# A change to a kernel

A Trainium2 kernel in Tile. Each change is traced through the code before it is run; then its result is given, and at the end why.

## The inputs

The reference program's inputs, by name, type and shape:

~~~text
x: float32 [8, 512, 32, 32]
L0_conv_Wq: float32 [512, 512]
L0_conv_bq: float32 [512]
L0_conv_Wk: float32 [512, 512]
L0_conv_bk: float32 [512]
L0_conv_Wv: float32 [512, 512]
L0_conv_bv: float32 [512]
L0_conv_Wp: float32 [512, 512]
L0_conv_bp: float32 [512]
L1_conv_g_w: float32 [256, 512]
L1_conv_g_b: float32 [256]
L1_conv_theta_w: float32 [256, 512]
L1_conv_theta_b: float32 [256]
L1_conv_phi_w: float32 [256, 512]
L1_conv_phi_b: float32 [256]
L1_conv_W_w: float32 [512, 256]
L1_conv_W_b: float32 [512]
L1_conv_gamma: float32 [512]
L1_conv_beta: float32 [512]
~~~

## The kernel

This version passes the check below.

~~~python
from contextlib import ExitStack
import concourse.bass as bass
import concourse.tile as tile
from concourse import mybir
from concourse.masks import make_identity
from concourse._compat import with_exitstack
F32 = mybir.dt.float32
I32 = mybir.dt.int32
AF = mybir.ActivationFunctionType
ALU = mybir.AluOpType
AX = mybir.AxisListType
PSUM = bass.MemoryType.PSUM
DRAM = bass.MemoryType.DRAM
P = 128
HEADS = 8
EPS = 1e-5
BOUND = 60.0
def attention_nonlocal_kernel(tc: tile.TileContext, a: dict, out: bass.AP):
    sound = unshifted(tc, a, out)
    with tc.If(sound < P):
        shifted(tc, a, out)
@with_exitstack
def unshifted(ctx: ExitStack, tc: tile.TileContext, a: dict, out: bass.AP):
    nc = tc.nc
    B, C, H, W = a["x"].shape
    N = H * W
    CC = C // P
    NB = N // P
    NH = N // 512
    D = C // HEADS
    NPAIR = HEADS // 2
    CI = a["WgT"].shape[1]
    IC = CI // P
    KEEP = 2
    RUN = 4
    LEAD = 128
    const = ctx.enter_context(tc.tile_pool(name="const", bufs=1))
    xp = ctx.enter_context(tc.tile_pool(name="xp", bufs=KEEP))
    big = ctx.enter_context(tc.tile_pool(name="big", bufs=3))
    psS = ctx.enter_context(tc.tile_pool(name="psS", bufs=3, space=PSUM))
    psO = ctx.enter_context(tc.tile_pool(name="psO", bufs=2, space=PSUM))
    dram = ctx.enter_context(tc.tile_pool(name="dram", bufs=1, space=DRAM))
    small = ctx.enter_context(tc.tile_pool(name="small", bufs=4))
    att_ctx = ExitStack()
    att = att_ctx.enter_context(tc.tile_pool(name="att", bufs=1))
    w2 = att_ctx.enter_context(tc.tile_pool(name="w2", bufs=2))
    we = att_ctx.enter_context(tc.tile_pool(name="we", bufs=9))
    x_v = a["x"].rearrange("b (cc p) h w -> b p cc (h w)", p=P)
    out_v = out.rearrange("b (cc p) h w -> b p cc (h w)", p=P)
    def pe(ins):
        tc.keep_in_program_order(ins)
    def load_x(b):
        t = xp.tile([P, CC, N], F32, tag="x", name=f"x_{b}")
        for cc in range(CC):
            nc.sync.dma_start(t[:, cc, :], x_v[b, :, cc, :])
        return t
    def load_w(pool, name):
        k, m = a[name].shape
        t = pool.tile([P, k // P, m], F32, tag=name, name=name)
        for c in range(k // P):
            nc.scalar.dma_start(t[:, c, :], a[name][c * P:(c + 1) * P, :])
        return t
    def load_col(name):
        t = const.tile(list(a[name].shape), F32, tag=name, name=name)
        nc.scalar.dma_start(t, a[name])
        return t
    wv = load_w(att, "WvT")
    x_next = load_x(0)
    bv_b = att.tile([P, 1, C], F32, tag="bv_b", name="bv_b")
    nc.sync.dma_start(bv_b[:, 0, :], a["bv"].partition_broadcast(P))
    wq, wk = load_w(att, "WqT"), load_w(att, "WkT")
    bq, bk, bp, gb, wb = (load_col(n) for n in ("bq", "bk", "bp", "gb", "Wb"))
    gamma, beta = load_col("gamma"), load_col("beta")
    wp = load_w(const, "WpT")
    tpb = const.tile([P, 1, 2 * CI], F32, tag="tpb", name="tpb")
    nc.sync.dma_start(tpb[:, 0, :CI], a["theta_b"].partition_broadcast(P))
    nc.sync.dma_start(tpb[:, 0, CI:], a["phi_b"].partition_broadcast(P))
    wtp = const.tile([P, CC, 2 * CI], F32, tag="wtp", name="wtp")
    nc.scalar.dma_start(wtp[:, :, :CI], a["WthetaT"].rearrange("(c p) f -> p c f", p=P))
    nc.scalar.dma_start(wtp[:, :, CI:], a["WphiT"].rearrange("(c p) f -> p c f", p=P))
    wg, ww = load_w(const, "WgT"), load_w(const, "WwT")
    ones = const.tile([P, D], F32, tag="ones", name="ones")
    nc.vector.memset(ones, 1.0)
    eps = const.tile([P, 1], F32, tag="eps", name="eps")
    nc.vector.memset(eps, EPS)
    stats = const.tile([P, CC, B * NH, 6], F32, tag="stats", name="stats")
    heads = const.tile([P, P], F32, tag="heads", name="heads")
    nc.vector.memset(heads, 0.0)
    for j in range(2):
        nc.vector.memset(heads[j * D:(j + 1) * D, j * D:(j + 1) * D], 1.0)
    gates = const.tile([P, B * NPAIR], F32, tag="gates", name="gates")
    spill = [dram.tile([P, CC, N], F32, tag=f"spill{b}", name=f"spill{b}") for b in range(B - KEEP)]
    def product(name, pieces):
        ps = psS.tile([P, 2, 512], F32, tag="s", name=name)
        for h, pairs in enumerate(pieces):
            for i, (l, r) in enumerate(pairs):
                pe(nc.tensor.matmul(ps[:, h, :], l, r, start=(i == 0), stop=(i == len(pairs) - 1)))
        return ps
    def halves(t):
        return t.rearrange("p (h n) -> p h n", h=NH)
    def values(b, xt, v, blocks):
        for i in blocks:
            ps = product(f"pv_{b}_{i}", [
                [(xt[:, c, j * P:(j + 1) * P], wv[:, c, :]) for c in range(CC)] for j in (2 * i, 2 * i + 1)])
            nc.vector.tensor_tensor(v[:, 2 * i:2 * i + 2, :], ps, bv_b.to_broadcast([P, 2, C]), ALU.add)
    def queries_keys(b, xt, p):
        q = w2.tile([P, N], F32, tag="q", name=f"q_{b}_{p}")
        k = w2.tile([P, N], F32, tag="k", name=f"k_{b}_{p}")
        co = slice(p * P, (p + 1) * P)
        def of(w):
            return [[(w[:, c, co], xt[:, c, h * 512:(h + 1) * 512]) for c in range(CC)] for h in range(NH)]
        ps = product(f"pk_{b}_{p}", of(wk))
        nc.scalar.activation(halves(k), ps, AF.Identity, bias=bk[:, p:p + 1])
        ps = product(f"pq_{b}_{p}", of(wq))
        nc.vector.tensor_scalar(halves(q), ps, bq[:, p:p + 1], float(D) ** -0.5, ALU.add, ALU.mult)
        peak = []
        for i, t in enumerate((k, q)):
            peak.append(small.tile([P, 1], F32, tag="peak", name=f"peak_{b}_{p}_{i}"))
            nc.vector.tensor_reduce(peak[i], t, AX.X, ALU.max, apply_absolute_value=True)
        nc.vector.tensor_tensor(peak[0], peak[0], peak[1], ALU.mult)
        return q, k, peak[0]
    def bound_scores(b, p, q, k, peak):
        ps = psS.tile([P, 2, 512], F32, tag="s", name=f"bound_{b}_{p}")
        pe(nc.tensor.matmul(ps[:, 0, :1], heads, peak, start=True, stop=True))
        gate = gates[:, b * NPAIR + p:b * NPAIR + p + 1]
        nc.vector.tensor_scalar(gate, ps[:, 0, :1], BOUND, 1.0, ALU.is_le, ALU.mult)
        nc.gpsimd.tensor_scalar(q, q, gate, 1.0, ALU.mult, ALU.mult)
    def attention(b, xt, v, qk, before_last):
        o = big.tile([P, CC, N], F32, tag="big", name=f"o_{b}")
        steps = [(p, h, m) for p in range(NPAIR) for h in range(NH) for m in range(NB)]
        runs = [steps[i:i + RUN] for i in range(0, len(steps), RUN)]
        es, accs, sums = {}, {}, {}
        def scores(run):
            for p, h, m in run:
                q, k, _ = qk[p]
                ps = psS.tile([P, 2, 512], F32, tag="s", name=f"ps_{b}_{p}_{h}_{m}")
                for j in range(2):
                    r = slice(j * D, (j + 1) * D)
                    pe(nc.tensor.matmul(ps[:, j, :], k[r, m * P:(m + 1) * P], q[r, h * 512:(h + 1) * 512],
                                        start=True, stop=True))
                e = we.tile([P, 2, 512], F32, tag="e", name=f"e_{b}_{p}_{h}_{m}")
                nc.scalar.activation(e, ps, AF.Exp)
                es[p, h, m] = e
                if m == 1:
                    accs[p, h] = w2.tile([P, 2, 512], F32, tag="acc", name=f"acc_{b}_{p}_{h}")
                    nc.vector.tensor_tensor(accs[p, h], es[p, h, 0], e, ALU.add)
                elif m > 1:
                    nc.vector.tensor_tensor(accs[p, h], accs[p, h], e, ALU.add)
        def columns(ps, lhsT, rhs, start, stop, lead):
            for j in range(2):
                to, l, r = ps[j * D:(j + 1) * D, :], lhsT(j), rhs(j)
                if lead and j == 0:
                    pe(nc.tensor.matmul(to[:, :LEAD], l, r[:, :LEAD], start=start, stop=False, skip_group_check=True))
                    pe(nc.tensor.matmul(to[:, LEAD:], l, r[:, LEAD:], start=False, stop=stop, skip_group_check=True))
                else:
                    pe(nc.tensor.matmul(to, l, r, start=start, stop=stop, skip_group_check=True))
        def normalize(p, h, lead):
            s = slice(h * 512, (h + 1) * 512)
            ps = psO.tile([P, 512], F32, tag="o", name=f"psum_{b}_{p}_{h}")
            acc = accs.pop((p, h))
            columns(ps, lambda j: ones, lambda j: acc[:, j, :], True, True, lead)
            ri = w2.tile([P, 512], F32, tag="ri", name=f"ri_{b}_{p}_{h}")
            nc.vector.reciprocal(ri, ps)
            nc.vector.tensor_tensor(o[:, p, s], o[:, p, s], ri, ALU.mult)
        def weighted(run, due):
            lead = True
            if due:
                normalize(*due.pop(), True)
                lead = False
            for p, h, m in run:
                if m == 0:
                    sums[p, h] = psO.tile([P, 512], F32, tag="o", name=f"po_{b}_{p}_{h}")
                ps, e = sums[p, h], es.pop((p, h, m))
                columns(ps, lambda j: v[:, m, (2 * p + j) * D:(2 * p + j + 1) * D], lambda j: e[:, j, :],
                        m == 0, m == NB - 1, lead)
                lead = False
                if m == NB - 1:
                    nc.scalar.copy(o[:, p, h * 512:(h + 1) * 512], sums.pop((p, h)))
                    due.append((p, h))
        due = []
        for i, run in enumerate(runs):
            scores(run)
            p = run[0][0]
            if i % 4 == 3 and p + 1 < NPAIR:
                bound_scores(b, p + 1, *qk[p + 1])
            if i:
                weighted(runs[i - 1], due)
            if i % 4 == 2 and p + 1 < NPAIR:
                qk[p + 1] = queries_keys(b, xt, p + 1)
        before_last()
        weighted(runs[-1], due)
        normalize(*due.pop(), False)
        return o
    def project(b, xt, o, after_first):
        for oc in range(CC):
            if oc == 1:
                after_first()
            ps = product(f"pp_{b}_{oc}", [
                [(wp[:, c, oc * P:(oc + 1) * P], o[:, c, h * 512:(h + 1) * 512]) for c in range(CC)]
                for h in range(NH)])
            nc.vector.scalar_tensor_tensor(
                halves(xt[:, oc, :]), ps, bp[:, oc:oc + 1], halves(xt[:, oc, :]), ALU.add, ALU.add)
    def nonlocal_(b, xt, fill):
        tp = big.tile([P, NB, 2 * CI], F32, tag="big", name=f"tp_{b}")
        for i in range(NB // 2):
            ps = product(f"ptp_{b}_{i}", [
                [(xt[:, c, j * P:(j + 1) * P], wtp[:, c, :]) for c in range(CC)] for j in (2 * i, 2 * i + 1)])
            nc.vector.tensor_tensor(tp[:, 2 * i:2 * i + 2, :], ps, tpb.to_broadcast([P, 2, 2 * CI]), ALU.add)
        g = []
        for d in range(IC):
            ps = product(f"pg_{b}_{d}", [
                [(wg[:, c, d * P:(d + 1) * P], xt[:, c, h * 512:(h + 1) * 512]) for c in range(CC)]
                for h in range(NH)])
            g.append(w2.tile([P, N], F32, tag="qk"[d], name=f"g_{b}_{d}"))
            nc.scalar.activation(halves(g[d]), ps, AF.Identity, bias=gb[:, d:d + 1])
        f = w2.tile([P, IC, CI], F32, tag="ri", name=f"f_{b}")
        ps = psS.tile([P, 2, 512], F32, tag="s", name=f"pf_{b}")
        for c in range(IC):
            for i in range(NB):
                pe(nc.tensor.matmul(ps[:, c, :CI], tp[:, i, c * P:(c + 1) * P], tp[:, i, CI:],
                                    start=(i == 0), stop=(i == NB - 1)))
        nc.scalar.mul(f, ps[:, :, :CI], 1.0 / N)
        fill(0)
        wf = w2.tile([P, IC, C], F32, tag="acc", name=f"wf_{b}")
        ps = product(f"pwf_{b}", [
            [(f[:, c, d * P:(d + 1) * P], ww[:, c, :]) for c in range(IC)] for d in range(IC)])
        nc.scalar.copy(wf, ps)
        fill(1)
        for oc in range(CC):
            ps = product(f"pz_{b}_{oc}", [
                [(wf[:, d, oc * P:(oc + 1) * P], g[d][:, h * 512:(h + 1) * 512]) for d in range(IC)]
                for h in range(NH)])
            nc.vector.scalar_tensor_tensor(
                halves(xt[:, oc, :]), ps, wb[:, oc:oc + 1], halves(xt[:, oc, :]), ALU.add, ALU.add)
            for h in range(NH):
                nc.vector.bn_stats(stats[:, oc, b * NH + h, :], xt[:, oc, h * 512:(h + 1) * 512])
            if b < B - KEEP:
                nc.sync.dma_start(spill[b][:, oc, :], xt[:, oc, :])
    def reload(b, pool, tag):
        t = pool.tile([P, CC, N], F32, tag=tag, name=f"z_{b}")
        for cc in range(CC):
            nc.sync.dma_start(t[:, cc, :], spill[b][:, cc, :])
        return t
    z = {}
    xt = x_next
    v = big.tile([P, NB, C], F32, tag="big", name="v_0")
    values(0, xt, v, range(NB // 2))
    qk = {0: queries_keys(0, xt, 0)}
    bound_scores(0, 0, *qk[0])
    for b in range(B):
        last = b == B - 1
        if not last:
            x_next = load_x(b + 1)
        v_next = []
        def before_last():
            if not last:
                v_next.append(big.tile([P, NB, C], F32, tag="big", name=f"v_{b + 1}"))
                values(b + 1, x_next, v_next[0], range(2))
        o = attention(b, xt, v, qk, before_last)
        if last:
            att_ctx.close()
            w2 = ctx.enter_context(tc.tile_pool(name="w2e", bufs=2))
            zp = ctx.enter_context(tc.tile_pool(name="zp", bufs=4))
            for i in range(4):
                z[i] = reload(i, zp, "z")
            z[4] = reload(4, big, "big")
        else:
            qk = {0: queries_keys(b + 1, x_next, 0)}
        def fill(i):
            if not last:
                values(b + 1, x_next, v_next[0], [2 + i])
        def after_first():
            if not last:
                bound_scores(b + 1, 0, *qk[0])
        project(b, xt, o, after_first)
        nonlocal_(b, xt, fill)
        if b >= B - KEEP:
            z[b] = xt
        xt = x_next
        v = v_next[0] if v_next else None
    z[5] = reload(5, big, "big")
    good = const.tile([P, 1], F32, tag="good", name="good")
    nc.vector.tensor_reduce(good, gates, AX.X, ALU.min)
    ps = psO.tile([P, 512], F32, tag="o", name="count")
    pe(nc.tensor.matmul(ps[:D, :1], ones, good, start=True, stop=True))
    count = const.tile([1, 1], I32, tag="count", name="count_i")
    nc.vector.tensor_copy(count, ps[:1, :1])
    sound = nc.values_load(count, min_val=0, max_val=P)
    mv = const.tile([P, CC, 2], F32, tag="mv", name="mv")
    for cc in range(CC):
        nc.vector.bn_aggr(mv[:, cc, :], stats[:, cc, :, :].rearrange("p s k -> p (s k)"))
    rstd = const.tile([P, CC], F32, tag="rstd", name="rstd")
    nc.scalar.activation(rstd, mv[:, :, 1], AF.Sqrt, bias=eps)
    nc.vector.reciprocal(rstd, rstd)
    gs = const.tile([P, CC], F32, tag="gs", name="gs")
    nc.vector.tensor_tensor(gs, rstd, gamma, ALU.mult)
    for b in sorted(z, reverse=True):
        for cc in range(CC):
            t = z[b][:, cc, :]
            nc.vector.tensor_scalar(t, t, mv[:, cc, 0:1], gs[:, cc:cc + 1], ALU.subtract, ALU.mult)
            nc.scalar.activation(t, t, AF.Identity, bias=beta[:, cc:cc + 1])
            nc.sync.dma_start(out_v[b, :, cc, :], t)
    return sound
@with_exitstack
def shifted(ctx: ExitStack, tc: tile.TileContext, a: dict, out: bass.AP):
    nc = tc.nc
    B, C, H, W = a["x"].shape
    N = H * W
    CC, NB, NH, D = C // P, N // P, N // 512, C // HEADS
    CI = a["WgT"].shape[1]
    IC = CI // P
    const = ctx.enter_context(tc.tile_pool(name="gconst", bufs=1))
    work = ctx.enter_context(tc.tile_pool(name="gwork", bufs=1))
    two = ctx.enter_context(tc.tile_pool(name="gtwo", bufs=2))
    ps2 = ctx.enter_context(tc.tile_pool(name="gps2", bufs=2, space=PSUM))
    ps1 = ctx.enter_context(tc.tile_pool(name="gps1", bufs=2, space=PSUM))
    dram = ctx.enter_context(tc.tile_pool(name="gdram", bufs=1, space=DRAM))
    x_v = a["x"].rearrange("b (cc p) h w -> b p cc (h w)", p=P)
    out_v = out.rearrange("b (cc p) h w -> b p cc (h w)", p=P)
    def load_w(name):
        k, m = a[name].shape
        t = const.tile([P, k // P, m], F32, tag=name, name=f"g_{name}")
        nc.sync.dma_start(t, a[name].rearrange("(c p) f -> p c f", p=P))
        return t
    def load_col(name):
        t = const.tile(list(a[name].shape), F32, tag=name, name=f"g_{name}")
        nc.sync.dma_start(t, a[name])
        return t
    def load_row(name):
        t = const.tile([P, a[name].shape[0]], F32, tag=name, name=f"g_{name}")
        nc.sync.dma_start(t, a[name].partition_broadcast(P))
        return t
    wq, wk, wv, wp, wth, wph, wg, ww = (
        load_w(n) for n in ("WqT", "WkT", "WvT", "WpT", "WthetaT", "WphiT", "WgT", "WwT"))
    bq, bk, bp, gb, wb, gamma, beta = (load_col(n) for n in ("bq", "bk", "bp", "gb", "Wb", "gamma", "beta"))
    bv, thb, phb = (load_row(n) for n in ("bv", "theta_b", "phi_b"))
    ident = const.tile([P, P], F32, tag="ident", name="g_ident")
    make_identity(nc, ident)
    eps = const.tile([P, 1], F32, tag="eps", name="g_eps")
    nc.vector.memset(eps, EPS)
    stats_d = dram.tile([B, P, CC, NH, 6], F32, tag="stats", name="g_stats")
    def mm(n, pairs, name):
        ps = ps1.tile([P, 512], F32, tag="mm", name=name)
        for i, (l, r) in enumerate(pairs):
            nc.tensor.matmul(ps[:, :n], l, r, start=(i == 0), stop=(i == len(pairs) - 1))
        return ps[:, :n]
    def image(b):
        xt = work.tile([P, CC, N], F32, tag="x", name="g_x")
        nc.sync.dma_start(xt, x_v[bass.ds(b, 1)].rearrange("b p cc n -> p (b cc) n"))
        v = work.tile([P, NB, C], F32, tag="v", name="g_v")
        o = work.tile([P, CC, N], F32, tag="o", name="g_o")
        for i in range(NB):
            ps = mm(C, [(xt[:, c, i * P:(i + 1) * P], wv[:, c, :]) for c in range(CC)], "g_pv")
            nc.vector.tensor_tensor(v[:, i, :], ps, bv, ALU.add)
        for p in range(HEADS // 2):
            co = slice(p * P, (p + 1) * P)
            q = two.tile([P, N], F32, tag="q", name="g_q")
            k = two.tile([P, N], F32, tag="k", name="g_k")
            for h in range(NH):
                s = slice(h * 512, (h + 1) * 512)
                ps = mm(512, [(wq[:, c, co], xt[:, c, s]) for c in range(CC)], "g_pq")
                nc.vector.tensor_scalar(q[:, s], ps, bq[:, p:p + 1], float(D) ** -0.5, ALU.add, ALU.mult)
                ps = mm(512, [(wk[:, c, co], xt[:, c, s]) for c in range(CC)], "g_pk")
                nc.scalar.activation(k[:, s], ps, AF.Identity, bias=bk[:, p:p + 1])
            for i in range(NB):
                pav = ps1.tile([P, 512], F32, tag="mm", name="g_pav")
                for j in range(2):
                    r = slice(j * D, (j + 1) * D)
                    ps = ps2.tile([P, N], F32, tag="s", name="g_ps")
                    for h in range(NH):
                        s = slice(h * 512, (h + 1) * 512)
                        nc.tensor.matmul(ps[:, s], q[r, i * P:(i + 1) * P], k[r, s], start=True, stop=True)
                    nm = two.tile([P, 1], F32, tag="nm", name="g_nm")
                    nc.vector.tensor_reduce(nm, ps, AX.X, ALU.max, negate=True)
                    e = two.tile([P, N], F32, tag="e", name="g_e")
                    sm = two.tile([P, 1], F32, tag="sm", name="g_sm")
                    nc.scalar.activation(e, ps, AF.Exp, bias=nm, accum_out=sm)
                    rs = two.tile([P, 1], F32, tag="rs", name="g_rs")
                    nc.vector.reciprocal(rs, sm)
                    nc.vector.tensor_scalar(e, e, rs, 1.0, ALU.mult, ALU.mult)
                    pt = ps2.tile([P, N], F32, tag="s", name="g_pst")
                    for m in range(NB):
                        nc.tensor.transpose(pt[:, m * P:(m + 1) * P], e[:, m * P:(m + 1) * P], ident)
                    et = two.tile([P, N], F32, tag="et", name="g_et")
                    nc.vector.tensor_copy(et, pt)
                    for m in range(NB):
                        nc.tensor.matmul(pav[r, :P], v[:, m, (2 * p + j) * D:(2 * p + j + 1) * D],
                                         et[:, m * P:(m + 1) * P], start=(m == 0), stop=(m == NB - 1))
                nc.vector.tensor_copy(o[:, p, i * P:(i + 1) * P], pav[:, :P])
        for oc in range(CC):
            for h in range(NH):
                s = slice(h * 512, (h + 1) * 512)
                ps = mm(512, [(wp[:, c, oc * P:(oc + 1) * P], o[:, c, s]) for c in range(CC)], "g_pp")
                nc.vector.scalar_tensor_tensor(
                    xt[:, oc, s], ps, bp[:, oc:oc + 1], xt[:, oc, s], ALU.add, ALU.add)
        th = work.tile([P, NB, CI], F32, tag="v", name="g_th")
        ph = work.tile([P, NB, CI], F32, tag="o", name="g_ph")
        for t, w, bias in ((th, wth, thb), (ph, wph, phb)):
            for i in range(NB):
                ps = mm(CI, [(xt[:, c, i * P:(i + 1) * P], w[:, c, :]) for c in range(CC)], "g_ptp")
                nc.vector.tensor_tensor(t[:, i, :], ps, bias, ALU.add)
        f = work.tile([P, IC, CI], F32, tag="f", name="g_f")
        for c in range(IC):
            ps = mm(CI, [(th[:, i, c * P:(c + 1) * P], ph[:, i, :]) for i in range(NB)], "g_pf")
            nc.scalar.mul(f[:, c, :], ps, 1.0 / N)
        g = work.tile([P, IC, N], F32, tag="g", name="g_g")
        for d in range(IC):
            for h in range(NH):
                s = slice(h * 512, (h + 1) * 512)
                ps = mm(512, [(wg[:, c, d * P:(d + 1) * P], xt[:, c, s]) for c in range(CC)], "g_pg")
                nc.scalar.activation(g[:, d, s], ps, AF.Identity, bias=gb[:, d:d + 1])
        wf = work.tile([P, IC, C], F32, tag="wf", name="g_wf")
        for d in range(IC):
            ps = mm(C, [(f[:, c, d * P:(d + 1) * P], ww[:, c, :]) for c in range(IC)], "g_pwf")
            nc.scalar.copy(wf[:, d, :], ps)
        st = work.tile([P, CC, NH, 6], F32, tag="st", name="g_st")
        for oc in range(CC):
            for h in range(NH):
                s = slice(h * 512, (h + 1) * 512)
                ps = mm(512, [(wf[:, d, oc * P:(oc + 1) * P], g[:, d, s]) for d in range(IC)], "g_pz")
                nc.vector.scalar_tensor_tensor(
                    xt[:, oc, s], ps, wb[:, oc:oc + 1], xt[:, oc, s], ALU.add, ALU.add)
                nc.vector.bn_stats(st[:, oc, h, :], xt[:, oc, s])
        nc.sync.dma_start(out_v[bass.ds(b, 1)].rearrange("b p cc n -> p (b cc) n"), xt)
        nc.sync.dma_start(stats_d[bass.ds(b, 1)].rearrange("b p c h k -> p (b c) h k"), st)
    with tc.For_i(0, B, 1) as b:
        image(b)
    stats = const.tile([P, B, CC, NH, 6], F32, tag="stats", name="g_stats_all")
    nc.sync.dma_start(stats, stats_d.rearrange("b p c h k -> p b c h k"))
    mv = const.tile([P, CC, 2], F32, tag="mv", name="g_mv")
    for cc in range(CC):
        one = work.tile([P, B, NH, 6], F32, tag="one", name="g_one")
        nc.vector.tensor_copy(one, stats[:, :, cc, :, :])
        nc.vector.bn_aggr(mv[:, cc, :], one.rearrange("p b h k -> p (b h k)"))
    rstd = const.tile([P, CC], F32, tag="rstd", name="g_rstd")
    nc.scalar.activation(rstd, mv[:, :, 1], AF.Sqrt, bias=eps)
    nc.vector.reciprocal(rstd, rstd)
    gs = const.tile([P, CC], F32, tag="gs", name="g_gs")
    nc.vector.tensor_tensor(gs, rstd, gamma, ALU.mult)
    with tc.For_i(0, B, 1) as b:
        t = work.tile([P, CC, N], F32, tag="x", name="g_z")
        at = out_v[bass.ds(b, 1)].rearrange("b p cc n -> p (b cc) n")
        nc.sync.dma_start(t, at)
        for cc in range(CC):
            nc.vector.tensor_scalar(
                t[:, cc, :], t[:, cc, :], mv[:, cc, 0:1], gs[:, cc:cc + 1], ALU.subtract, ALU.mult)
            nc.scalar.activation(t[:, cc, :], t[:, cc, :], AF.Identity, bias=beta[:, cc:cc + 1])
        nc.sync.dma_start(at, t)
def kernel(**inputs):
    import numpy as np
    import concourse.bacc as bacc
    from concourse.bass_utils import run_bass_kernel_spmd
    def whole(v):
        return np.ascontiguousarray(np.asarray(v))
    def turned(v):
        return np.ascontiguousarray(np.asarray(v).T)
    def columns(v):
        return np.ascontiguousarray(np.asarray(v).reshape(-1, P).T)
    l0, l1 = "L0_conv_", "L1_conv_"
    given = {
        "x": whole(inputs["x"]),
        "WqT": turned(inputs[l0 + "Wq"]),
        "WkT": turned(inputs[l0 + "Wk"]),
        "WvT": turned(inputs[l0 + "Wv"]),
        "WpT": turned(inputs[l0 + "Wp"]),
        "bq": columns(inputs[l0 + "bq"]),
        "bk": columns(inputs[l0 + "bk"]),
        "bv": whole(inputs[l0 + "bv"]),
        "bp": columns(inputs[l0 + "bp"]),
        "WgT": turned(inputs[l1 + "g_w"]),
        "WthetaT": turned(inputs[l1 + "theta_w"]),
        "WphiT": turned(inputs[l1 + "phi_w"]),
        "WwT": turned(inputs[l1 + "W_w"]),
        "gb": columns(inputs[l1 + "g_b"]),
        "theta_b": whole(inputs[l1 + "theta_b"]),
        "phi_b": whole(inputs[l1 + "phi_b"]),
        "Wb": columns(inputs[l1 + "W_b"]),
        "gamma": columns(inputs[l1 + "gamma"]),
        "beta": columns(inputs[l1 + "beta"]),
    }
    nc = bacc.Bacc("TRN2", target_bir_lowering=False, num_devices=1)
    aps = {
        n: nc.dram_tensor(f"in_{n}_dram", v.shape, mybir.dt.from_np(v.dtype), kind="ExternalInput").ap()
        for n, v in given.items()
    }
    out = nc.dram_tensor("out_0_dram", given["x"].shape, F32, kind="ExternalOutput").ap()
    with tile.TileContext(nc) as tc:
        attention_nonlocal_kernel(tc, aps, out)
    r = run_bass_kernel_spmd(nc, [{f"in_{n}_dram": v for n, v in given.items()}], core_ids=[0])
    return r.results[0]["out_0_dram"]
~~~

## The check

Each version is built for the chip and then run in the instruction-level simulator with its race detector on. The run must end, and the outputs must be finite and agree with the reference within bounds. A version can fail by a data race, a semaphore race, a deadlock, NaN or inf, wrong values, a read of memory that it has not written, or a refusal by the build. The simulator fills memory that was never written with NaN and refuses most reads of bytes that still belong to an earlier tile. Tile gives a tile its slot at its first write; tiles of one tag take their slots in the order in which the code first writes them, while other ready work may be reordered; a deadlock over slots is found when the kernel is built.

## Change 1, to the kernel above

~~~diff
--- before.py
+++ after.py
@@ -28,6 +28,7 @@
     NB = N // P
     NH = N // 512
     D = C // HEADS
+    SCALE = float(D) ** -0.5
     NPAIR = HEADS // 2
     CI = a["WgT"].shape[1]
     IC = CI // P
@@ -35,50 +36,130 @@
     RUN = 4
     LEAD = 128
     const = ctx.enter_context(tc.tile_pool(name="const", bufs=1))
-    xp = ctx.enter_context(tc.tile_pool(name="xp", bufs=KEEP))
-    big = ctx.enter_context(tc.tile_pool(name="big", bufs=3))
-    psS = ctx.enter_context(tc.tile_pool(name="psS", bufs=3, space=PSUM))
+    small = ctx.enter_context(tc.tile_pool(name="small", bufs=4))
+    xp = ctx.enter_context(tc.tile_pool(name="xp", bufs=2))
+    mats = ctx.enter_context(tc.tile_pool(name="mats", bufs=1))
+    wr = ctx.enter_context(tc.tile_pool(name="wr", bufs=3))
+    w2 = ctx.enter_context(tc.tile_pool(name="w2", bufs=2))
+    ring = ctx.enter_context(tc.tile_pool(name="ring", bufs=12))
+    psS = ctx.enter_context(tc.tile_pool(name="psS", bufs=1, space=PSUM))
     psO = ctx.enter_context(tc.tile_pool(name="psO", bufs=2, space=PSUM))
     dram = ctx.enter_context(tc.tile_pool(name="dram", bufs=1, space=DRAM))
-    small = ctx.enter_context(tc.tile_pool(name="small", bufs=4))
-    att_ctx = ExitStack()
-    att = att_ctx.enter_context(tc.tile_pool(name="att", bufs=1))
-    w2 = att_ctx.enter_context(tc.tile_pool(name="w2", bufs=2))
-    we = att_ctx.enter_context(tc.tile_pool(name="we", bufs=9))
     x_v = a["x"].rearrange("b (cc p) h w -> b p cc (h w)", p=P)
     out_v = out.rearrange("b (cc p) h w -> b p cc (h w)", p=P)
     def pe(ins):
         tc.keep_in_program_order(ins)
+    free = ["s0", "s1", "s2"]
+    def bank(tag, name):
+        return psS.tile([P, 2, 512], F32, tag=tag, name=name)
+    def next_bank(name):
+        free.append(free.pop(0))
+        return bank(free[-1], name)
+    def block(name):
+        return ring.tile([P, 2, 512], F32, tag="e", name=name)
     def load_x(b):
         t = xp.tile([P, CC, N], F32, tag="x", name=f"x_{b}")
         for cc in range(CC):
             nc.sync.dma_start(t[:, cc, :], x_v[b, :, cc, :])
         return t
-    def load_w(pool, name):
-        k, m = a[name].shape
-        t = pool.tile([P, k // P, m], F32, tag=name, name=name)
-        for c in range(k // P):
-            nc.scalar.dma_start(t[:, c, :], a[name][c * P:(c + 1) * P, :])
-        return t
     def load_col(name):
         t = const.tile(list(a[name].shape), F32, tag=name, name=name)
         nc.scalar.dma_start(t, a[name])
         return t
-    wv = load_w(att, "WvT")
-    x_next = load_x(0)
-    bv_b = att.tile([P, 1, C], F32, tag="bv_b", name="bv_b")
-    nc.sync.dma_start(bv_b[:, 0, :], a["bv"].partition_broadcast(P))
-    wq, wk = load_w(att, "WqT"), load_w(att, "WkT")
-    bq, bk, bp, gb, wb = (load_col(n) for n in ("bq", "bk", "bp", "gb", "Wb"))
+    turned = {n: a[n].rearrange("(c p) f -> p c f", p=P) for n in ("WqT", "WvT", "WkT", "WpT", "WgT")}
+    theta, phi = (a[n].rearrange("(c p) f -> p c f", p=P) for n in ("WthetaT", "WphiT"))
+    kept, corner = {}, {}
+    def quarter(name, m, k):
+        ks = slice(k * CC // 2, (k + 1) * CC // 2)
+        if name == "tp":
+            return (theta, phi)[m][:, ks, :]
+        half = turned[name].shape[2] // 2
+        return turned[name][:, ks, m * half:(m + 1) * half]
+    def weight_sums(w, a21, eng):
+        for to, l, r, op in ((3, a21, w[:, 2], ALU.add), (4, w[:, 3], w[:, 0], ALU.subtract),
+                             (5, w[:, 0], a21, ALU.subtract), (6, w[:, 1], w[:, 4], ALU.subtract)):
+            eng.tensor_tensor(w[:, to], l, r, op)
+    def load_w(name, b, dma, eng):
+        half = quarter(name, 0, 0).shape[2]
+        w = wr.tile([P, 7, 2, half], F32, tag="w", name=f"w_{name}_{b}")
+        if b:
+            dma.dma_start(w, kept[name])
+            return w
+        a21 = block(f"a21_{name}")[:, :, :half]
+        for to, m, k in ((w[:, 0], 0, 0), (w[:, 1], 0, 1), (w[:, 2], 1, 1), (a21, 1, 0)):
+            dma.dma_start(to, quarter(name, m, k))
+        weight_sums(w, a21, eng)
+        kept[name] = dram.tile([P, 7, 2, half], F32, tag=f"kept_{name}", name=f"kept_{name}")
+        dma.dma_start(kept[name], w)
+        corner[name] = a21
+        return w
+    def join_bias(w):
+        for oc in range(CC):
+            m, mc = divmod(oc, CC // 2)
+            ps = next_bank(f"pbp_{oc}")
+            for c in range(CC):
+                k, kc = divmod(c, CC // 2)
+                quarter = {(0, 0): w[:, 0], (0, 1): w[:, 1], (1, 0): corner["WpT"], (1, 1): w[:, 2]}[m, k]
+                pe(nc.tensor.matmul(ps[:, 0, :1], quarter[:, kc, mc * P:(mc + 1) * P], bv[:, c:c + 1],
+                                    start=(c == 0), stop=(c == CC - 1)))
+            nc.vector.tensor_tensor(bp[:, oc:oc + 1], bp[:, oc:oc + 1], ps[:, 0, :1], ALU.add)
+    def data_sums(quarters, name, width=2):
+        b11, b12, b21, b22 = quarters
+        t = [block(f"t{i}_{name}")[:, :width, :] for i in range(4)]
+        nc.vector.tensor_tensor(t[0], b12, b11, ALU.subtract)
+        nc.vector.tensor_tensor(t[1], b22, t[0], ALU.subtract)
+        nc.vector.tensor_tensor(t[2], b22, b12, ALU.subtract)
+        nc.vector.tensor_tensor(t[3], b21, t[1], ALU.subtract)
+        return {"11": b11, "21": b21, "22": b22, "t1": t[0], "t2": t[1], "t3": t[2], "t4": t[3]}
+    def quarters_of(t):
+        return [t[:, k * CC // 2:(k + 1) * CC // 2, h * 512:(h + 1) * 512] for k in range(2) for h in range(NH)]
+    SEVEN = (("11", 0, "11", 0, "11", True), ("s1t1", 3, "t1", 1, "22", True), ("s2t2", 4, "t2", 0, "12", True),
+             ("s4", 6, "22", 1, "12", False), ("s3t3", 5, "t3", 0, "22", False), ("12", 1, "21", 2, "11", False),
+             ("t4", 2, "t4", 0, "21", True))
+    def seven(name, w, data, positions_out, first, add, between=None):
+        nk, half = w.shape[2], w.shape[3]
+        tags = list(free)
+        slots, begun = {}, set()
+        for n, (what, wi, di, s, to, is_first) in enumerate(SEVEN):
+            if s not in slots:
+                slots[s] = bank(tags[s], f"{name}_{s}")
+            ps, d = slots[s], data[di]
+            if positions_out:
+                parts = [(ps.rearrange("p h (i f) -> p (h i) f", f=half)[:, i, :], i * half // 512,
+                          lambda k, i=i: d[:, k, i * P:(i + 1) * P], lambda k: w[:, wi, k, :])
+                         for i in range(512 // P)]
+            else:
+                parts = [(ps[:, m, :], m, lambda k, m=m: w[:, wi, k, m * P:(m + 1) * P], lambda k: d[:, k, :])
+                         for m in range(half // P)]
+            for to_ps, at, lhsT, rhs in parts:
+                for k in range(nk):
+                    pe(nc.tensor.matmul(to_ps, lhsT(k), rhs(k), start=(s, at) not in begun, stop=(k == nk - 1),
+                                        skip_group_check=True))
+                    begun.add((s, at))
+            (first if is_first else add)(to, ps)
+            if between and n in between:
+                between[n]()
+        free[:] = [tags[1], tags[2], tags[0]]
+    def rows(q):
+        return slice((int(q[0]) - 1) * CC // 2, int(q[0]) * CC // 2)
+    def cols(q):
+        return slice((int(q[1]) - 1) * 512, int(q[1]) * 512)
+    def add_to(t):
+        def add(q, ps):
+            at = t[:, rows(q), cols(q)]
+            nc.vector.tensor_tensor(at, at, ps, ALU.add)
+        return add
+    w = {"q": load_w("WqT", 0, nc.scalar, nc.vector)}
+    xt = load_x(0)
+    w["v"] = load_w("WvT", 0, nc.scalar, nc.gpsimd)
+    w["k"] = load_w("WkT", 0, nc.scalar, nc.gpsimd)
+    bq, bk, bv, bp, gb, wb = (load_col(n) for n in ("bq", "bk", "bvc", "bp", "gb", "Wb"))
     gamma, beta = load_col("gamma"), load_col("beta")
-    wp = load_w(const, "WpT")
-    tpb = const.tile([P, 1, 2 * CI], F32, tag="tpb", name="tpb")
-    nc.sync.dma_start(tpb[:, 0, :CI], a["theta_b"].partition_broadcast(P))
-    nc.sync.dma_start(tpb[:, 0, CI:], a["phi_b"].partition_broadcast(P))
-    wtp = const.tile([P, CC, 2 * CI], F32, tag="wtp", name="wtp")
-    nc.scalar.dma_start(wtp[:, :, :CI], a["WthetaT"].rearrange("(c p) f -> p c f", p=P))
-    nc.scalar.dma_start(wtp[:, :, CI:], a["WphiT"].rearrange("(c p) f -> p c f", p=P))
-    wg, ww = load_w(const, "WgT"), load_w(const, "WwT")
+    tpb = const.tile([P, 2, 1, CI], F32, tag="tpb", name="tpb")
+    nc.sync.dma_start(tpb[:, 0, 0, :], a["theta_b"].partition_broadcast(P))
+    nc.sync.dma_start(tpb[:, 1, 0, :], a["phi_b"].partition_broadcast(P))
+    ww = const.tile([P, IC, C], F32, tag="ww", name="ww")
+    nc.sync.dma_start(ww, a["WwT"].rearrange("(c p) f -> p c f", p=P))
     ones = const.tile([P, D], F32, tag="ones", name="ones")
     nc.vector.memset(ones, 1.0)
     eps = const.tile([P, 1], F32, tag="eps", name="eps")
@@ -90,56 +171,50 @@
         nc.vector.memset(heads[j * D:(j + 1) * D, j * D:(j + 1) * D], 1.0)
     gates = const.tile([P, B * NPAIR], F32, tag="gates", name="gates")
     spill = [dram.tile([P, CC, N], F32, tag=f"spill{b}", name=f"spill{b}") for b in range(B - KEEP)]
-    def product(name, pieces):
-        ps = psS.tile([P, 2, 512], F32, tag="s", name=name)
-        for h, pairs in enumerate(pieces):
-            for i, (l, r) in enumerate(pairs):
-                pe(nc.tensor.matmul(ps[:, h, :], l, r, start=(i == 0), stop=(i == len(pairs) - 1)))
-        return ps
     def halves(t):
         return t.rearrange("p (h n) -> p h n", h=NH)
-    def values(b, xt, v, blocks):
-        for i in blocks:
-            ps = product(f"pv_{b}_{i}", [
-                [(xt[:, c, j * P:(j + 1) * P], wv[:, c, :]) for c in range(CC)] for j in (2 * i, 2 * i + 1)])
-            nc.vector.tensor_tensor(v[:, 2 * i:2 * i + 2, :], ps, bv_b.to_broadcast([P, 2, C]), ALU.add)
-    def queries_keys(b, xt, p):
-        q = w2.tile([P, N], F32, tag="q", name=f"q_{b}_{p}")
-        k = w2.tile([P, N], F32, tag="k", name=f"k_{b}_{p}")
-        co = slice(p * P, (p + 1) * P)
-        def of(w):
-            return [[(w[:, c, co], xt[:, c, h * 512:(h + 1) * 512]) for c in range(CC)] for h in range(NH)]
-        ps = product(f"pk_{b}_{p}", of(wk))
-        nc.scalar.activation(halves(k), ps, AF.Identity, bias=bk[:, p:p + 1])
-        ps = product(f"pq_{b}_{p}", of(wq))
-        nc.vector.tensor_scalar(halves(q), ps, bq[:, p:p + 1], float(D) ** -0.5, ALU.add, ALU.mult)
-        peak = []
-        for i, t in enumerate((k, q)):
-            peak.append(small.tile([P, 1], F32, tag="peak", name=f"peak_{b}_{p}_{i}"))
-            nc.vector.tensor_reduce(peak[i], t, AX.X, ALU.max, apply_absolute_value=True)
-        nc.vector.tensor_tensor(peak[0], peak[0], peak[1], ALU.mult)
-        return q, k, peak[0]
-    def bound_scores(b, p, q, k, peak):
-        ps = psS.tile([P, 2, 512], F32, tag="s", name=f"bound_{b}_{p}")
-        pe(nc.tensor.matmul(ps[:, 0, :1], heads, peak, start=True, stop=True))
-        gate = gates[:, b * NPAIR + p:b * NPAIR + p + 1]
-        nc.vector.tensor_scalar(gate, ps[:, 0, :1], BOUND, 1.0, ALU.is_le, ALU.mult)
-        nc.gpsimd.tensor_scalar(q, q, gate, 1.0, ALU.mult, ALU.mult)
-    def attention(b, xt, v, qk, before_last):
-        o = big.tile([P, CC, N], F32, tag="big", name=f"o_{b}")
+    def heads_of(b, what, w, bias, data):
+        t = mats.tile([P, CC, N], F32, tag=what, name=f"{what}_{b}")
+        peak = small.tile([P, CC], F32, tag=f"peak_{what}", name=f"peak_{what}_{b}")
+        def first(q, ps):
+            for m in range(2):
+                c = rows(q).start + m
+                nc.scalar.activation(t[:, c, cols(q)], ps[:, m, :], AF.Identity, bias=bias[:, c:c + 1])
+        seven(f"p{what}_{b}", w, data, False, first, add_to(t))
+        for c in range(CC):
+            nc.vector.tensor_reduce(peak[:, c:c + 1], t[:, c, :], AX.X, ALU.max, apply_absolute_value=True)
+        return t, peak
+    def values(b, w, data):
+        v = mats.tile([P, NB, C], F32, tag="v", name=f"v_{b}")
+        def at(q):
+            return v[:, (int(q[1]) - 1) * NB // 2:int(q[1]) * NB // 2, (int(q[0]) - 1) * C // 2:int(q[0]) * C // 2]
+        def as_v(ps):
+            return ps.rearrange("p h (i f) -> p (h i) f", f=C // 2)
+        seven(f"pv_{b}", w, data, True, lambda q, ps: nc.scalar.copy(at(q), as_v(ps)),
+              lambda q, ps: nc.vector.tensor_tensor(at(q), at(q), as_v(ps), ALU.add))
+        return v
+    def bound_scores(b, q, k, peak_q, peak_k):
+        nc.vector.tensor_tensor(peak_q, peak_q, peak_k, ALU.mult)
+        ps = next_bank(f"bound_{b}")
+        pe(nc.tensor.matmul(ps[:, 0, :CC], heads, peak_q, start=True, stop=True))
+        gate = gates[:, b * NPAIR:(b + 1) * NPAIR]
+        nc.vector.tensor_scalar(gate, ps[:, 0, :CC], BOUND / SCALE, 1.0, ALU.is_le, ALU.mult)
+        for p in range(NPAIR):
+            nc.gpsimd.tensor_scalar(q[:, p, :], q[:, p, :], gate[:, p:p + 1], 1.0, ALU.mult, ALU.mult)
+    def attention(b, q, k, v, before_last):
+        o = mats.tile([P, CC, N], F32, tag="o", name=f"o_{b}")
         steps = [(p, h, m) for p in range(NPAIR) for h in range(NH) for m in range(NB)]
         runs = [steps[i:i + RUN] for i in range(0, len(steps), RUN)]
         es, accs, sums = {}, {}, {}
         def scores(run):
             for p, h, m in run:
-                q, k, _ = qk[p]
-                ps = psS.tile([P, 2, 512], F32, tag="s", name=f"ps_{b}_{p}_{h}_{m}")
+                ps = next_bank(f"ps_{b}_{p}_{h}_{m}")
                 for j in range(2):
                     r = slice(j * D, (j + 1) * D)
-                    pe(nc.tensor.matmul(ps[:, j, :], k[r, m * P:(m + 1) * P], q[r, h * 512:(h + 1) * 512],
+                    pe(nc.tensor.matmul(ps[:, j, :], k[r, p, m * P:(m + 1) * P], q[r, p, h * 512:(h + 1) * 512],
                                         start=True, stop=True))
-                e = we.tile([P, 2, 512], F32, tag="e", name=f"e_{b}_{p}_{h}_{m}")
-                nc.scalar.activation(e, ps, AF.Exp)
+                e = block(f"e_{b}_{p}_{h}_{m}")
+                nc.scalar.activation(e, ps, AF.Exp, scale=SCALE)
                 es[p, h, m] = e
                 if m == 1:
                     accs[p, h] = w2.tile([P, 2, 512], F32, tag="acc", name=f"acc_{b}_{p}_{h}")
@@ -180,105 +255,143 @@
         due = []
         for i, run in enumerate(runs):
             scores(run)
-            p = run[0][0]
-            if i % 4 == 3 and p + 1 < NPAIR:
-                bound_scores(b, p + 1, *qk[p + 1])
             if i:
                 weighted(runs[i - 1], due)
-            if i % 4 == 2 and p + 1 < NPAIR:
-                qk[p + 1] = queries_keys(b, xt, p + 1)
         before_last()
         weighted(runs[-1], due)
         normalize(*due.pop(), False)
         return o
-    def project(b, xt, o, after_first):
+    def project(b, xt, o, w, between):
+        def first(q, ps):
+            for m in range(2):
+                c = rows(q).start + m
+                at = xt[:, c, cols(q)]
+                nc.vector.scalar_tensor_tensor(at, ps[:, m, :], bp[:, c:c + 1], at, ALU.add, ALU.add)
+        seven(f"pp_{b}", w, data_sums(quarters_of(o), f"o_{b}"), False, first, add_to(xt), between)
+    def theta_phi(b, w, data):
+        tp = mats.tile([P, NB, 2 * CI], F32, tag="o", name=f"tp_{b}")
+        def at(q):
+            return tp[:, (int(q[1]) - 1) * NB // 2:int(q[1]) * NB // 2, (int(q[0]) - 1) * CI:int(q[0]) * CI]
+        def as_tp(ps):
+            return ps.rearrange("p h (i f) -> p (h i) f", f=CI)
+        seven(f"ptp_{b}", w, data, True,
+              lambda q, ps: nc.vector.tensor_tensor(
+                  at(q), as_tp(ps), tpb[:, int(q[0]) - 1].to_broadcast([P, NB // 2, CI]), ALU.add),
+              lambda q, ps: nc.vector.tensor_tensor(at(q), at(q), as_tp(ps), ALU.add))
+        return tp
+    def nonlocal_(b, xt, data, tp, wg):
+        g = [w2.tile([P, N], F32, tag="acc", name=f"g_{b}_{d}") for d in range(IC)]
+        f = w2.tile([P, IC, CI], F32, tag="ri", name=f"f_{b}")
+        def make_f():
+            ps = bank(free[2], f"pf_{b}")
+            for c in range(IC):
+                for i in range(NB):
+                    pe(nc.tensor.matmul(ps[:, c, :CI], tp[:, i, c * P:(c + 1) * P], tp[:, i, CI:],
+                                        start=(i == 0), stop=(i == NB - 1)))
+            nc.scalar.mul(f, ps[:, :, :CI], 1.0 / N)
+        def part(q):
+            return g[int(q[0]) - 1][:, cols(q)]
+        def first(q, ps):
+            d = int(q[0]) - 1
+            nc.scalar.activation(part(q), ps[:, 0, :], AF.Identity, bias=gb[:, d:d + 1])
+        seven(f"pg_{b}", wg, data, False, first,
+              lambda q, ps: nc.vector.tensor_tensor(part(q), part(q), ps[:, 0, :], ALU.add), {5: make_f})
+        wf = block(f"wf_{b}")
+        ws = block(f"ws_{b}")
+        ps = next_bank(f"pwf_{b}")
+        for d in range(IC):
+            for c in range(IC):
+                pe(nc.tensor.matmul(ps[:, d, :], f[:, c, d * P:(d + 1) * P], ww[:, c, :],
+                                    start=(c == 0), stop=(c == IC - 1)))
+        nc.scalar.copy(wf, ps)
+        half = C // 2
+        w = [wf[:, 0, :half], wf[:, 1, :half], wf[:, 1, half:]] + [ws[:, i, j * half:(j + 1) * half]
+                                                                 for i in range(2) for j in range(2)]
+        tg = block(f"tg0_{b}"), block(f"tg1_{b}")
+        t = [tg[i // 2][:, i % 2, :] for i in range(4)]
+        b11, b12, b21, b22 = (g[k][:, h * 512:(h + 1) * 512] for k in range(2) for h in range(NH))
+        for to, l, r in ((t[0], b12, b11), (t[1], b22, t[0]), (t[2], b22, b12), (t[3], b21, t[1])):
+            nc.vector.tensor_tensor(to, l, r, ALU.subtract)
+        for to, l, r, op in ((3, wf[:, 0, half:], w[2], ALU.add), (4, w[3], w[0], ALU.subtract),
+                             (5, w[0], wf[:, 0, half:], ALU.subtract), (6, w[1], w[4], ALU.subtract)):
+            nc.vector.tensor_tensor(w[to], l, r, op)
+        class Blocks:
+            shape = (P, 7, 1, half)
+            def __getitem__(self, at):
+                _, i, k, m = at
+                return w[i][:, m]
+        def first_z(q, ps):
+            for m in range(2):
+                c = rows(q).start + m
+                at = xt[:, c, cols(q)]
+                nc.vector.scalar_tensor_tensor(at, ps[:, m, :], wb[:, c:c + 1], at, ALU.add, ALU.add)
+        data = {"11": b11, "21": b21, "22": b22, "t1": t[0], "t2": t[1], "t3": t[2], "t4": t[3]}
+        data = {n: d.rearrange("p (k n) -> p k n", k=1) for n, d in data.items()}
+        seven(f"pz_{b}", Blocks(), data, False, first_z, add_to(xt))
         for oc in range(CC):
-            if oc == 1:
-                after_first()
-            ps = product(f"pp_{b}_{oc}", [
-                [(wp[:, c, oc * P:(oc + 1) * P], o[:, c, h * 512:(h + 1) * 512]) for c in range(CC)]
-                for h in range(NH)])
-            nc.vector.scalar_tensor_tensor(
-                halves(xt[:, oc, :]), ps, bp[:, oc:oc + 1], halves(xt[:, oc, :]), ALU.add, ALU.add)
-    def nonlocal_(b, xt, fill):
-        tp = big.tile([P, NB, 2 * CI], F32, tag="big", name=f"tp_{b}")
-        for i in range(NB // 2):
-            ps = product(f"ptp_{b}_{i}", [
-                [(xt[:, c, j * P:(j + 1) * P], wtp[:, c, :]) for c in range(CC)] for j in (2 * i, 2 * i + 1)])
-            nc.vector.tensor_tensor(tp[:, 2 * i:2 * i + 2, :], ps, tpb.to_broadcast([P, 2, 2 * CI]), ALU.add)
-        g = []
-        for d in range(IC):
-            ps = product(f"pg_{b}_{d}", [
-                [(wg[:, c, d * P:(d + 1) * P], xt[:, c, h * 512:(h + 1) * 512]) for c in range(CC)]
-                for h in range(NH)])
-            g.append(w2.tile([P, N], F32, tag="qk"[d], name=f"g_{b}_{d}"))
-            nc.scalar.activation(halves(g[d]), ps, AF.Identity, bias=gb[:, d:d + 1])
-        f = w2.tile([P, IC, CI], F32, tag="ri", name=f"f_{b}")
-        ps = psS.tile([P, 2, 512], F32, tag="s", name=f"pf_{b}")
-        for c in range(IC):
-            for i in range(NB):
-                pe(nc.tensor.matmul(ps[:, c, :CI], tp[:, i, c * P:(c + 1) * P], tp[:, i, CI:],
-                                    start=(i == 0), stop=(i == NB - 1)))
-        nc.scalar.mul(f, ps[:, :, :CI], 1.0 / N)
-        fill(0)
-        wf = w2.tile([P, IC, C], F32, tag="acc", name=f"wf_{b}")
-        ps = product(f"pwf_{b}", [
-            [(f[:, c, d * P:(d + 1) * P], ww[:, c, :]) for c in range(IC)] for d in range(IC)])
-        nc.scalar.copy(wf, ps)
-        fill(1)
-        for oc in range(CC):
-            ps = product(f"pz_{b}_{oc}", [
-                [(wf[:, d, oc * P:(oc + 1) * P], g[d][:, h * 512:(h + 1) * 512]) for d in range(IC)]
-                for h in range(NH)])
-            nc.vector.scalar_tensor_tensor(
-                halves(xt[:, oc, :]), ps, wb[:, oc:oc + 1], halves(xt[:, oc, :]), ALU.add, ALU.add)
             for h in range(NH):
                 nc.vector.bn_stats(stats[:, oc, b * NH + h, :], xt[:, oc, h * 512:(h + 1) * 512])
             if b < B - KEEP:
                 nc.sync.dma_start(spill[b][:, oc, :], xt[:, oc, :])
-    def reload(b, pool, tag):
-        t = pool.tile([P, CC, N], F32, tag=tag, name=f"z_{b}")
+    z = {}
+    def reload(b, tag):
+        t = mats.tile([P, CC, N], F32, tag=tag, name=f"z_{b}")
         for cc in range(CC):
             nc.sync.dma_start(t[:, cc, :], spill[b][:, cc, :])
-        return t
-    z = {}
-    xt = x_next
-    v = big.tile([P, NB, C], F32, tag="big", name="v_0")
-    values(0, xt, v, range(NB // 2))
-    qk = {0: queries_keys(0, xt, 0)}
-    bound_scores(0, 0, *qk[0])
+        z[b] = [t[:, cc, :] for cc in range(CC)]
+    def reload_chunks(b):
+        z[b] = []
+        for cc in range(CC):
+            t = block(f"z_{b}_{cc}").rearrange("p h n -> p (h n)")
+            nc.sync.dma_start(t, spill[b][:, cc, :])
+            z[b].append(t)
+    data = data_sums(quarters_of(xt), "x_0")
+    q, peak_q = heads_of(0, "q", w["q"], bq, data)
+    v = values(0, w["v"], data)
+    k, peak_k = heads_of(0, "k", w["k"], bk, data)
+    bound_scores(0, q, k, peak_q, peak_k)
     for b in range(B):
         last = b == B - 1
+        nxt = {}
         if not last:
-            x_next = load_x(b + 1)
-        v_next = []
+            nxt["x"] = load_x(b + 1)
+        else:
+            w["p"], w["tp"], w["g"] = (load_w(n, b, nc.sync, None) for n in ("WpT", "tp", "WgT"))
         def before_last():
             if not last:
-                v_next.append(big.tile([P, NB, C], F32, tag="big", name=f"v_{b + 1}"))
-                values(b + 1, x_next, v_next[0], range(2))
-        o = attention(b, xt, v, qk, before_last)
-        if last:
-            att_ctx.close()
-            w2 = ctx.enter_context(tc.tile_pool(name="w2e", bufs=2))
-            zp = ctx.enter_context(tc.tile_pool(name="zp", bufs=4))
-            for i in range(4):
-                z[i] = reload(i, zp, "z")
-            z[4] = reload(4, big, "big")
+                nxt["data"] = data_sums(quarters_of(nxt["x"]), f"x_{b + 1}")
+                nxt["q"], nxt["peak_q"] = heads_of(b + 1, "q", w["q"], bq, nxt["data"])
+                w["p"] = load_w("WpT", b, nc.sync, nc.gpsimd)
+        o = attention(b, q, k, v, before_last)
+        between = None
+        if not last:
+            v = values(b + 1, w["v"], nxt["data"])
+            w["tp"] = load_w("tp", b, nc.sync, nc.gpsimd)
+            k, peak_k = heads_of(b + 1, "k", w["k"], bk, nxt["data"])
+            w["g"] = load_w("WgT", b, nc.sync, nc.gpsimd)
+            q, peak_q = nxt["q"], nxt["peak_q"]
+            between = {0: lambda: bound_scores(b + 1, q, k, peak_q, peak_k)}
         else:
-            qk = {0: queries_keys(b + 1, x_next, 0)}
-        def fill(i):
-            if not last:
-                values(b + 1, x_next, v_next[0], [2 + i])
-        def after_first():
-            if not last:
-                bound_scores(b + 1, 0, *qk[0])
-        project(b, xt, o, after_first)
-        nonlocal_(b, xt, fill)
+            for i, tag in enumerate("vqk"):
+                reload(i, tag)
+        if b == 0:
+            join_bias(w["p"])
+        project(b, xt, o, w["p"], between)
+        if b < B - 2:
+            w["q"] = load_w("WqT", b + 2, nc.sync, None)
+        data = data_sums(quarters_of(xt), f"x1_{b}")
+        tp = theta_phi(b, w["tp"], data)
+        if b < B - 2:
+            w["v"] = load_w("WvT", b + 2, nc.sync, None)
+        nonlocal_(b, xt, data, tp, w["g"])
+        if b < B - 2:
+            w["k"] = load_w("WkT", b + 2, nc.sync, None)
         if b >= B - KEEP:
-            z[b] = xt
-        xt = x_next
-        v = v_next[0] if v_next else None
-    z[5] = reload(5, big, "big")
+            z[b] = [xt[:, cc, :] for cc in range(CC)]
+        xt = nxt.get("x")
+    reload(3, "o")
+    for b in range(4, B - KEEP):
+        reload_chunks(b)
     good = const.tile([P, 1], F32, tag="good", name="good")
     nc.vector.tensor_reduce(good, gates, AX.X, ALU.min)
     ps = psO.tile([P, 512], F32, tag="o", name="count")
@@ -296,7 +409,7 @@
     nc.vector.tensor_tensor(gs, rstd, gamma, ALU.mult)
     for b in sorted(z, reverse=True):
         for cc in range(CC):
-            t = z[b][:, cc, :]
+            t = z[b][cc]
             nc.vector.tensor_scalar(t, t, mv[:, cc, 0:1], gs[:, cc:cc + 1], ALU.subtract, ALU.mult)
             nc.scalar.activation(t, t, AF.Identity, bias=beta[:, cc:cc + 1])
             nc.sync.dma_start(out_v[b, :, cc, :], t)
@@ -466,6 +579,7 @@
         "bq": columns(inputs[l0 + "bq"]),
         "bk": columns(inputs[l0 + "bk"]),
         "bv": whole(inputs[l0 + "bv"]),
+        "bvc": columns(inputs[l0 + "bv"]),
         "bp": columns(inputs[l0 + "bp"]),
         "WgT": turned(inputs[l1 + "g_w"]),
         "WthetaT": turned(inputs[l1 + "theta_w"]),
~~~

### Trace

1. The diff, hunk by hunk.
 - Pools: `xp` 2, `mats` 1 buffer (tags q, k, v, o), `wr` 3, `w2` 2, `ring` 12. `psS` goes from one tag with 3 slots to `bufs=1` with tags s0, s1, s2, handed out through the list `free`.
 - Weights: `load_w` builds seven quarter blocks, saves them to DRAM tiles `kept_*`, and reads them back when `b` is nonzero.
 - `join_bias` folds bv through Wp into bp, reading `corner["WpT"]` from `ring`.
 - `data_sums`, `SEVEN` and `seven`: seven half-size products over three PSUM slots, with `between` callbacks.
 - `heads_of`, `values`, `project`, `theta_phi`, `nonlocal_` are rewritten on `seven`; Exp takes `scale=SCALE`.
 - Main loop: weight loads rotate, `bound_scores` for the next image becomes `between[0]` of `project`, and reloads use `mats` tags and ring blocks.
 - Host: a new input `bvc`.

2. Space. The code's widths give C=512, N=1024, CC=4, NB=8, CI=256, IC=2; the explicit reloads of z up to 5 with KEEP=2 give B=8. Bytes per partition: `xp` 2*16384=32768; `mats` 4*16384=65536; `wr` 3*7*2*256*4=43008; `w2` 2*(4096+2048)=12288; `ring` 12*4096=49152. Together 202752. `const`: 2048 (tpb) + 4096 (ww) + 256 + 1536 + 512 + 128, plus fourteen small tiles at 32 bytes = 448, so 9024. `small`: 8*32=256. The total is 212032, against about 212,800 usable. It fits by about 800 bytes. PSUM is 3*2 banks for `psS` and 2 for `psO`, exactly the 8 banks. Closed.

3. Is the seven-product algebra right? With A11=w0, A12=w1, A22=w2: w3=A21+A22, w4=w3-A11, w5=A11-A21, w6=A12-w4. Data: t1=B12-B11, t2=B22-t1, t3=B22-B12, t4=B21-t2.
 - n=0: slot 0 = A11B11, the start of "11".
 - n=1: slot 1 = w3t1, the start of "22".
 - n=2: slot 0 gains w4t2, the start of "12".
 - n=3: slot 1 gains w6B22, added to "12".
 - n=4: slot 0 gains w5t3, added to "22".
 - n=5: slot 2 = A12B21, added to "11".
 - n=6: slot 0 gains A22t4, the start of "21".
 The results are the four standard Winograd quarters, t4's sign included. The algebra closes, and it shows that slot 0 is live from n=0 through n=6.

4. Does the flag `start=(s, at) not in begun` serve two column groups in one bank? For `values`, half=256 gives four parts with `at` 0,0,1,1. Part 0 starts bank 0. Part 1's first matmul has no start and finds its columns' bits cleared. The Trainium skill's PSUM page says such a matmul overwrites and later ones add, and that this idiom needs disjoint columns, which these are. All write 128 partitions. Synchronised reads between additions are allowed by the same page. Closed.

5. Does `Blocks` match? `w[0..2]` are wf[:,0,:256], wf[:,1,:256], wf[:,1,256:], and A21 is wf[:,0,256:]; indices 3 to 6 lie in `ws`. `nk`=1 and `d[:, 0, :]` is [P,512]. Closed. For WgT half=128, so m takes only 0 and the callbacks read `ps[:, 0, :]`. Closed.

6. Do three `wr` slots suffice? Loads run q0, v0, k0, then p0 after `heads_of(1, "q")`, tp0 after `values(1)`, g0 after k's product. Then q2, v2, k2 come after project, theta_phi and nonlocal. Each newcomer follows the last reader of the block three back. At b=6 nothing is loaded for b+2, and b=7 fetches p, tp, g from `kept`, written at b=0. Closed.

7. `mats` with one buffer: q_{b+1} is first written after the last `scores`, v_{b+1} after the last `weighted`, k_{b+1} after `attention`, tp_b after `data_sums` and project have read o_b. The ring at b=0: four `t*_x_1`, a21_WpT, a21_tp, a21_WgT, then four `t*_o`. That is 11, and older exponentials have had their readers issued. `join_bias` still finds a21_WpT, since a slot is released only after all accessors of its tile. Closed.

8. PSUM tags around `between`. `seven` takes `tags = list(free)` and does not touch `free` until its end. Let `free` be [X, Y, Z] when `project` of b=0 begins.
 - n=0: `slots[s] = bank(tags[s], ...)` gives slot 0 the tag X; four matmuls (m=0,1 by k=0,1) write it and `first` reads it.
 - `if between and n in between: between[n]()` runs `bound_scores(1, ...)`.
 - There `ps = next_bank(f"bound_{b}")` executes `free.append(free.pop(0))` and `return bank(free[-1], name)`. The popped element is X, so the bound tile also has tag X.
 Is X free then? `psS` has `bufs=1`. The old tile `pp_0_0` is still used by n=2, n=4 and n=6, as step 3 shows. A slot is released only after all accessors of its tile, so `bound_1` cannot get its slot before n=6's matmuls and their read.

9. Can the bound matmul move behind n=6? It is wrapped in `pe(...)`, and so is every matmul of `seven`; `pe` calls `tc.keep_in_program_order`. The bound matmul was traced after n=0 and before n=1, so n=2's matmuls into slot 0 must follow it. The cycle is: `bound_1` waits for the release of `pp_0_0`; that release waits for products 2, 4, 6; those wait behind `bound_1`'s matmul on the tensor queue. Neither the values of X, Y, Z nor timing matters, since the popped element is always `tags[0]`.

10. Does the other callback have the same shape? `make_f` runs at n=5 with `bank(free[2], ...)`, and `free` is untouched there, so it is `tags[2]`. Slot 2 is used only at n=5 and its `add` is already traced. n=6 uses slot 0. No cycle. The initial `bound_scores(0, ...)` and `join_bias` call `next_bank` outside any `seven`, where all three tags have finished readers. The fault is confined to `between = {0: ...}`, met first at b=0.

11. Operands: `gpsimd` touches only SBUF in `weight_sums` and the gate; each vector operation has at most one PSUM input; `bvc` is supplied by the host and loaded through `load_col`. The names `quarter` and `w` rebound inside `join_bias` and `nonlocal_` are local and do not disturb the outer ones. Nothing there stops tracing earlier.

12. Weighing: space fits narrowly, and the algebra and weight rotation close. The bound tile taken from the tag of a still accumulating slot is certain on every schedule, so the forecast is a slot deadlock, found when the kernel is built, in the first `project`.

Verdict before the run: it deadlocks (chance of passing: 4 in 100).

### Result

The version deadlocked.

~~~text
DeadlockException: Deadlock detected!
Tile x_2_1412 (needed by I-1413, InstDMACopy from kernel.py::63) is waiting for a slot of tag 'x' of pool 'xp' (bufs=2); all of that tag's slots are held by x_0_96, x_1_341.
Tile w_WqT_2_1228 (needed by I-1229, InstDMACopy from kernel.py::86) is waiting for a slot of tag 'w' of pool 'wr' (bufs=3); all of that tag's slots are held by w_WgT_0_1134, w_WpT_0_979, w_tp_0_1074.
Tile bound_1_1186 (needed by I-1187, InstMatmult from kernel.py::199) is waiting for a slot of tag 's0' of pool 'psS' (bufs=1); all of that tag's slots are held by pp_0_0_1178.
If the tiles on a line above must be live at the same time, raise bufs= for their tag or give some of them another tag.
  line 601, in kernel: with tile.TileContext(nc) as tc:
~~~

## Trying a fix

Steps 8 and 9 found this fault. The message's `bound_1_1186` waits at matmul I-1187 for tag 's0', held by `pp_0_0_1178`, slot 0 of `project`. The lines for `x_2_1412` and `w_WqT_2_1228` wait for readers behind that stopped tensor queue.

~~~diff
--- before.py
+++ after.py
@@ -196,5 +196,5 @@
     def bound_scores(b, q, k, peak_q, peak_k):
         nc.vector.tensor_tensor(peak_q, peak_q, peak_k, ALU.mult)
-        ps = next_bank(f"bound_{b}")
+        ps = bank(free[2], f"bound_{b}")
         pe(nc.tensor.matmul(ps[:, 0, :CC], heads, peak_q, start=True, stop=True))
         gate = gates[:, b * NPAIR:(b + 1) * NPAIR]
~~~

Inside `project`, `free[2]` is `tags[2]`, whose slot 2 starts only at n=5, so the bound tile is read and released before then. In the call before the loop it names a tag whose readers are already traced. No space is added. The `x` and `w` waits should clear once `project` of image 0 ends. The remaining risk is a fault hidden in code that the build has not reached, or wrong values, since nothing has been simulated yet. Chance of passing: 83 in 100.

The patched version passed the check.

The pass bears out the cause and the one-line patch, which cures the fault and keeps the change; it was not run on a chip. Product 5 now waits for the gate's read, and the call before the loop takes the tag of slot 0 of `heads_of(0, "k", ...)`, so it waits for the reads of product 6 by `first`. The forecast's "waits should clear once `project` of image 0 ends" holds for the `w` wait only: the `x` wait also needs `nonlocal_`, which still reads and spills `x_0`.

## Why change 1 failed

The rule that decides the case comes from the code and the message: with `bufs=1`, a tag's next tile waits for every accessor of the present one, and `pe` keeps the matmuls in traced order, so a bound matmul placed ahead of the holder's later products can never run. Before the change, `bound_scores` drew from tag `s` with `bufs=3`, between products whose accesses had all been traced.

On a chip. The build stops while the instructions are being ordered, so no program exists and nothing reaches a chip.

The trace in hindsight. Steps 8 and 9 decided it: the tag popped by `next_bank` inside `project` is always `tags[0]`, and program order closes the cycle. Recounted: 202752 + 9024 + 256 = 212032 bytes, about 800 below the limit of about 212,800; PSUM 6 + 2 = 8 banks. The pass of the patched version settles for the check the doubts about space, the seven products, the start flags, and the rotation of `wr` and `ring`, since it keeps all of them. Step 10 rightly cleared `make_f` of any cycle, and the patched version passed with it unchanged.

To carry over. When a callback runs in the middle of a multi-product accumulation and takes a PSUM tile from a rotating list of single-slot tags, check whether the list has already been advanced past the tags that the accumulation still holds, and whether the matmuls are kept in program order.
